# Attention, routed experts, context attention and a product-key feed-forward over 32 tiles

A Trainium2 kernel in raw Bass, and a series of changes to it. Each change is traced through the code, then its result is given.

The kernel carries 32 tiles of 128 tokens through an attention step, a routed expert step, a second attention over the context and a last feed-forward that combines a dense path with a product-key path. Each engine has its own program, and explicit semaphores order everything between engines; `begin` raises some of them by one before any work is done. The last step takes the tiles in 16 pairs, indexed within a pair by `p`, and is pipelined: in one turn the engines compute the similarities, scores and exponentials of tile pair `i` while they mask, weigh and write back tile pair `i - 1`. PSUM bank `4 * p + 1` holds the similarities and later the transposed weights, and the other three banks of each `p` hold the hidden layer, the scores and the output sum. On the vector engine the class `Steps` counts same-engine dependencies on one semaphore that is cleared at each turn.

## The inputs

The reference program's inputs, by name, type and shape:

~~~text
x: float32 [32, 128, 128]
ctx_1024: float32 [32, 77, 128]
L0_xattn_Wq: float32 [128, 128]
L0_xattn_bq: float32 [128]
L0_xattn_Wk: float32 [128, 128]
L0_xattn_bk: float32 [128]
L0_xattn_Wv: float32 [128, 128]
L0_xattn_bv: float32 [128]
L0_xattn_Wo: float32 [128, 128]
L0_xattn_bo: float32 [128]
L0_ffn_Wg: float32 [128, 16]
L0_ffn_w1: float32 [16, 128, 512]
L0_ffn_w2: float32 [16, 512, 128]
L1_ffn_W_up: float32 [512, 128]
L1_ffn_W_down: float32 [128, 512]
L1_ffn_W_q: float32 [512, 128]
L1_ffn_keys: float32 [4, 64, 2, 64]
L1_ffn_down_embed: float32 [512, 128]
L1_ffn_up_embed: float32 [512, 128]
~~~

## The kernel

This version passes the check below. Parts that the changes do not touch are left out, as marked.

~~~python
from contextlib import ExitStack
import numpy as np
import concourse.bass as bass
from concourse import mybir
F32 = mybir.dt.float32
BF16 = mybir.dt.bfloat16
U32 = mybir.dt.uint32
ALU = mybir.AluOpType
ACT = mybir.ActivationFunctionType
AXX = mybir.AxisListType.X
P = 128
D = 128
NT = 32
BT = 4
NB = NT // BT
NI = NB // 2
TK = 77
HEADS_A = 16
DH = D // HEADS_A
KJ = TK // HEADS_A
KA = KJ * HEADS_A
NE = 16
CAP = NT * P // NE
F = 512
FC = F // P
NBUF = 4
HP = 4
NK = 64
TOP = 8
PE_N = 512
XI = PE_N // NK
LATE = 4
SUMS = TOP + (TOP - 1) * LATE
DENSE = XI * NK
WIDE = DENSE + SUMS
HD = 1
EPS = 1e-5
MASKED = -1e30
DUMP = NT * P
class Steps:
    def __init__(self, eng, sem):
        self.eng, self.sem, self.n = eng, sem, 0
    def turn(self):
        self.eng.sem_clear(self.sem)
        self.n = 0
    def mark(self, ins):
        ins.then_inc(self.sem, 1)
        self.n += 1
        return self.n
    def need(self, n):
        self.eng.wait_ge(self.sem, n)
    def __call__(self, ins):
        self.need(self.mark(ins))
def program(nc, a):
    with ExitStack() as ctx:
        def sb(name, shape, dt=F32):
            return ctx.enter_context(nc.sbuf_tensor(f"{name}_sb", shape, dt))
        def sem(name):
            return ctx.enter_context(nc.semaphore(name))
        bank = [ctx.enter_context(nc.psum_tensor(f"bank{n}", [P, 512], F32)) for n in range(8)]
# ... lines 61 to 187 left out
        def load_expert(eng, e, b):
            eng.dma_start(w1[b][:, :], a["w1"][bass.ds(e, 1), :, :].rearrange("o m f -> m (o f)")).then_inc(w_in[b], 16)
            eng.dma_start(w2[b][:, :, :], a["w2"][bass.ds(e, 1), :, :].rearrange("o (c f) m -> f (o c) m", c=FC)
                          ).then_inc(w_in[b], 16)
        x_rows = a["x"].rearrange("b t d -> t b d")
        out_rows = a["out"].rearrange("b t d -> t b d")
        def begin(eng, sems, by=1):
            for s in sems:
                eng.sem_inc(s, by)
        def hold(eng, s, value):
            eng.wait_ge(s, value)
            eng.sem_inc(held, 1)
        @block.sync
        def _(sp):
            begin(sp, (*x_in, *xe_in, *y_out, *xt_in), 16)
            for t, name in ((wk_t, "wk_t"), (wv_t, "wv_t"), (wq, "wq"), (wo_t, "wo_t")):
                sp.dma_start(t[:, :], a[name]).then_inc(wts_a, 16)
            with sp.Fori(0, NI) as i:
                for p in two:
                    sp.wait_ge(x_in[p], 16 + 32 * i)
                    sp.dma_start(x_all[:, bass.ds(i * 2 * BT + p * BT, BT), :],
                                 x_rows[:, bass.ds(i * 2 * BT + p * BT, BT), :]).then_inc(x_in[p], 16)
                    sp.dma_start(ctx_t[:, bass.ds(i * 2 * BT + p * BT, BT), :],
                                 a["ctx_t"][:, bass.ds(i * 2 * BT + p * BT, BT), :]).then_inc(x_in[p], 16)
            for p in two:
                sp.wait_ge(scattered[p], 16 * BT * NI)
            def experts(i, more):
                for b in range(NBUF):
                    sp.wait_ge(xe_in[b], 16 + 16 * i)
                    sp.wait_ge(xet_mm, 1 + NBUF * i)
                    sp.dma_start(xe[b][:, :, :],
                                 a["slots"][bass.ds(i * NBUF * CAP + b * CAP, CAP), :].rearrange("(s p) d -> p s d", p=P)
                                 ).then_inc(xe_in[b], 16)
                for b in range(NBUF):
                    sp.wait_ge(y_ready, 1 + NBUF * i + b + 1)
                    sp.dma_start(a["made"][bass.ds(i * NBUF * CAP + b * CAP, CAP), :].rearrange("(s p) d -> p s d", p=P),
                                 ye[b % 2][:, :, :]).then_inc(y_out[b % 2], 16)
                    if more:
                        load_expert(sp, i * NBUF + NBUF + b, b)
            with sp.Fori(0, NE // NBUF - 1) as i:
                experts(i, True)
            experts(NE // NBUF - 1, False)
            def load_d(i):
                for p in two:
                    sp.wait_ge(up_mm, 1 + 2 * i)
                    sp.wait_ge(xt_in[p], 16 + 16 * i)
                    sp.dma_start(xt[p][:, :], x3_t[:, bass.ds(i * 2 + p, 1), :].rearrange("d o t -> d (o t)")
                                 ).then_inc(xt_in[p], 16)
            def store_d(i):
                for p in two:
                    sp.wait_ge(x4_ready, 1 + 2 * i + p + 1)
                    sp.dma_start(out_rows[:, bass.ds(i * 2 + p, 1), :],
                                 x_all[:, bass.ds(i * 2 + p, 1), :]).then_inc(stored[p], 16)
            sp.wait_ge(xt3_ready, 1 + NB)
            load_d(0)
            load_d(1)
            with sp.Fori(2, NT // 2) as i:
                load_d(i)
                store_d(i - 2)
            store_d(NT // 2 - 2)
            store_d(NT // 2 - 1)
            for p in two:
                sp.wait_ge(stored[p], 16 * (NT // 2))
        @block.gpsimd
        def _(pool):
# ... lines 253 to 282 left out
            def root(ready, dst, src, done):
                pool.wait_ge(*ready)
                pool.tensor_tensor(dst, src, minus_half[:, 0:BT], ALU.pow).then_inc(done, 1)
            with pool.Fori(0, NI) as i:
# ... lines 287 to 290 left out
                for p in two:
                    hold(pool, rows_ready, 2 * i + p + 1)
                    for t in range(BT):
                        pool.indirect_dma_start(out=a["slots"], out_offset=bass.IndirectOffsetOnAxis(
                            ap=scatter_row[p][:, t:t + 1], axis=0), in_=xh[p][:, t, :], in_offset=None
                        ).then_inc(scattered[p], 16)
                for p in two:
# ... lines 298 to 301 left out
            def gathers(i):
                for p in two:
                    pool.wait_ge(x2_ready, 1 + 2 * i)
                    pool.tensor_copy(made_row[p][:, :], gather_row[:, bass.ds(i * 2 * BT + p * BT, BT)]).then_inc(made_row_ready, 1)
                    hold(pool, made_row_ready, 2 * i + p + 1)
                    for t in range(BT):
                        pool.indirect_dma_start(out=yg[p][:, t, :], out_offset=None, in_=a["made"],
                                                in_offset=bass.IndirectOffsetOnAxis(
                            ap=made_row[p][:, t:t + 1], axis=0)
                        ).then_inc(gathered[p], 16)
            def roots_c(i, after):
                for q in two:
                    root((cstat_ready, 4 * i + after + q + 1),
                         rstd[q][:, :],
                         (ve3 if after else ve)[q][:, :], crstd_ready)
# ... lines 317 to 323 left out
            def sums(i):
                for p in two:
                    pool.wait_ge(near_ready, 2 * i + p + 1)
                    pool.tensor_tensor(vv[p][:, :, 0:DENSE].rearrange("p h (i j) -> p h i j", i=XI),
                                       near[p][:, :, 2 * TOP:3 * TOP].unsqueeze(3).broadcast_to([P, HP, XI, NK]),
                                       sim_y[p][:, :, :].unsqueeze(2).broadcast_to([P, HP, XI, NK]),
                                       ALU.add).then_inc(vv_ready, 1)
            def weigh_p(j):
                for p in two:
                    pool.wait_ge(score_ready, 1 + 2 * j + p + 1)
                    pool.wait_ge(masked_ready, 2 * j + p + 1)
                    pool.tensor_tensor(pp[p][:, HD:HP, :], pp[p][:, HD:HP, :],
                                       score[p][:, :].unsqueeze(1).broadcast_to([P, HP - HD, WIDE]),
                                       ALU.mult).then_inc(weigh_pool, 1)
            sums(0)
            with pool.Fori(1, NT // 2) as i:
                weigh_p(i - 1)
                sums(i)
            weigh_p(NT // 2 - 1)
        @block.scalar
        def _(act):
            begin(act, (xht_ready, at_ready, xet_ready, cpt_ready, score_ready, h1_ready, xt3_ready))
            for t, src in ((bq[:, :], a["bq"].rearrange("(e o) -> e o", o=1)), (bk[:, :], a["bk"].rearrange("(e o) -> e o", o=1)),
                           (bv[:, :], a["bv"].rearrange("(e o) -> e o", o=1)), (wg[:, :], a["wg"]),
                           (bo_rows[:, :], a["bo"].rearrange("(o e) -> o e", o=1).broadcast_to([KA, D]))):
                act.dma_start(t, src).then_inc(wts_a, 16)
            act.dma_start(wq1[:, :, :], a["w_q"].rearrange("(c q) d -> q c d", q=P)).then_inc(wts_z, 16)
            act.dma_start(keys1[:, :, :], a["keys"]).then_inc(wts_z, 16)
            for b in range(NBUF):
                load_expert(act, b, b)
            act.dma_start(ctx_nat[:, :, :], a["ctx"].rearrange("b k d -> k b d")).then_inc(ctx_in, 16)
            for t, src in ((w_up_t[:, :], a["w_up_t"]), (w_down_t[:, :, :], a["w_down_t"].rearrange("(c i) d -> i c d", c=FC)),
                           (down_t[:, :], a["down_t"]), (up_e[:, :, :], a["up_e"].rearrange("(c i) d -> i c d", c=FC))):
                act.dma_start(t, src).then_inc(wts_d, 16)
            def copy(done, dst, src):
                act.activation(dst, src, ACT.Copy).then_inc(done, 1)
            with act.Fori(0, NI) as i:
                def each(ready, work, k=1):
                    for p in two:
                        act.wait_ge(ready, 2 * i + p + 1)
                        work(p)
                each(xnt_mm, lambda p: copy(xnt_ready, xn_t[p][:, :, :], bank[4 * p + 2][:, :].rearrange("p (b t) -> p b t", b=BT)))
                def g_out(p):
                    act.activation(gk[p][:, :, :], bank[4 * p + 1][:, 0:BT * KA].rearrange("p (b k) -> p b k", b=BT), ACT.Copy)
                    copy(g_ready, ck[p][:, :, :], bank[4 * p + 1][0:1, BT * KA:2 * BT * KA].rearrange("p (b k) -> p b k", b=BT))
                each(g_mm, g_out)
                each(shift_ready, lambda p: act.activation(attn[p][:, :, :], attn[p][:, :, :], ACT.Exp, scale=DH ** -0.5
                                                           ).then_inc(exp_ready, 1))
                each(at_mm, lambda p: copy(at_ready, attn_t[p][:, :, :], bank[4 * p + 3][0:KA, :].rearrange("p (b t) -> p b t", b=BT)))
                each(xht_mm, lambda p: copy(xht_ready, xn_t[p][:, :, :], bank[4 * p + 2][:, :].rearrange("p (b t) -> p b t", b=BT)))
                each(lshift_ready, lambda p: act.activation(lexp[p][:, :, :], lexp[p][:, :, :], ACT.Exp).then_inc(lexp_ready, 1))
            with act.Fori(0, NE // NBUF) as i:
                def slots_out(b):
                    act.wait_ge(h_mm, 1 + NBUF * i + max(b - 1, 0))
                    act.wait_ge(xet_mm, 1 + NBUF * i + b + 1)
                    copy(xet_ready, xe_t[b % 2][:, :], bank[b % 2][:, 0:CAP])
                def relu_lo(b):
                    act.wait_ge(y_mm, 1 + NBUF * i + max(b - 1, 0))
                    act.wait_ge(h_mm, 1 + NBUF * i + b + 1)
                    act.activation(he[b % 2][:, 0:2, :], bank[2 + 2 * (b % 2)][:, :].rearrange("p (c s) -> p c s", c=2),
                                   ACT.Relu).then_inc(h_lo, 1)
# ... lines 385 to 390 left out
            with act.Fori(0, NI) as i:
                def each(ready, work):
                    for p in two:
                        act.wait_ge(ready, 2 * i + p + 1)
                        work(p)
                each(cxnt_mm, lambda p: copy(cxnt_ready, xn_t[p][:, :, :], bank[4 * p][:, :].rearrange("p (b t) -> p b t", b=BT)))
                def exps(p):
                    for t in range(BT):
                        ins = act.activation(sc[p][:, t, :], sc[p][:, t, :], ACT.Exp, bias=cmax[p][:, t:t + 1],
                                             accum_out=csum[p][:, t:t + 1])
                    ins.then_inc(cexp_ready, 1)
                each(cmax_ready, exps)
                each(cpt_mm, lambda p: copy(cpt_ready, p_t[p][:, :, :], bank[4 * p + 2][0:TK, :].rearrange("p (b t) -> p b t", b=BT)))
                each(xt3_mm, lambda p: copy(xt3_ready, x3_t[:, bass.ds(i * 2 * BT + p * BT, BT), :],
                                            bank[4 * p][:, :].rearrange("p (b t) -> p b t", b=BT)))
            def front(i):
                for p in two:
                    act.wait_ge(sim_mm, 2 * i + p + 1)
                    both = bank[4 * p + 1][:, :].rearrange("p (s h k) -> p s h k", s=2, h=HP)
                    act.activation(sim_x[p][:, :, 2 * TOP:], both[:, 0], ACT.Copy)
                    copy(sim_ready, sim_y[p][:, :, :], both[:, 1])
            def hidden(i):
                for p in two:
                    act.wait_ge(up_mm, 1 + 2 * i + p + 1)
                    act.wait_ge(down_mm, 1 + 2 * i)
                    act.activation(h1[p][:, :, :], bank[4 * p][:, :].rearrange("p (c t) -> p c t", c=FC), ACT.Silu
                                   ).then_inc(h1_ready, 1)
            def silus(j, p):
                act.wait_ge(weigh_dve, 2 * j + p + 1)
                act.activation(pp[p][:, 0:HD, :], pp[p][:, 0:HD, :], ACT.Silu)
                act.wait_ge(weigh_pool, 2 * j + p + 1)
                for h in range(HD, HP):
                    ins = act.activation(pp[p][:, h, :], pp[p][:, h, :], ACT.Silu, scale=bsum[p][:, h:h + 1])
                ins.then_inc(silu_ready, 1)
            def score_out(i, p):
                act.wait_ge(score_mm, 2 * i + p + 1)
                act.activation(score[p][:, 0:PE_N], bank[4 * p + 2][:, :], ACT.Copy)
                copy(score_ready, score[p][:, PE_N:WIDE], bank[4 * p + 2][:, PE_N - 1:PE_N].broadcast_to([P, SUMS]))
            def exps(i, p):
                act.wait_ge(best_ready, 2 * i + p + 1)
                act.activation(bexp[p][:, :, :], best[p][:, :, :], ACT.Exp).then_inc(bexp_ready, 1)
                act.wait_ge(vv_ready, 2 * i + p + 1)
                act.activation(pp[p][:, :, :], vv[p][:, :, :], ACT.Exp).then_inc(pp_ready, 1)
            def turn(i, j):
                if i is not None:
                    front(i)
                for p in two:
                    if j is not None:
                        silus(j, p)
                    if i is not None:
                        score_out(i, p)
                if i is not None:
                    hidden(i)
                    for p in two:
                        if j is not None:
                            act.wait_ge(wt_mm, 2 * j + p + 1)
                        exps(i, p)
            turn(0, None)
            with act.Fori(1, NT // 2) as i:
                turn(i, i - 1)
            turn(None, NT // 2 - 1)
        @block.tensor
        def _(pe):
            begin(pe, (xet_mm, h_mm, y_mm, up_mm, down_mm))
            pe.wait_ge(consts, 1)
            pe.wait_ge(wts_z, 32)
            for s in two:
                for h in range(HP):
                    c, lo = s * 2 + h // 2, (h % 2) * NK
                    ins = pe.matmul(bank[6 + h % 2][:, c * NK:(c + 1) * NK], wq1[lo:lo + NK, c, :],
                                    keys1[lo:lo + NK, c, :], start=True, stop=True, skip_group_check=True)
# ... lines 462 to 465 left out
            with pe.Fori(0, NI) as i:
                def turn(p):
                    return 2 * i + p + 1
                for p in two:
                    pe.wait_ge(x_in[p], 16 + 32 * i + 32)
                    pe.wait_ge(loc_read, 1 + 2 * i)
                    kv = bank[4 * p][:, :].rearrange("p (v b k) -> p v b k", v=2, b=BT)
                    pe.matmul(kv[:, 0], wk_t[:, :], ctx_t[:, bass.ds(i * 2 * BT + p * BT, BT), 0:KA], start=True, stop=True)
                    pe.matmul(kv[:, 1], wv_t[:, :], ctx_t[:, bass.ds(i * 2 * BT + p * BT, BT), 0:KA], start=True, stop=True).then_inc(kv_mm, 1)
                for p in two:
                    pe.wait_ge(xn_ready, turn(p))
                    pe.wait_ge(xht_ready, 1 + 2 * i)
                    for t in range(BT):
                        ins = pe.transpose(bank[4 * p + 2][:, t * P:(t + 1) * P], xn[p][:, t, :], ident[:, :])
                    ins.then_inc(xnt_mm, 1)
                for p in two:
                    pe.wait_ge(km_ready, turn(p))
                    pe.wait_ge(x1_ready, 1 + 2 * i)
                    kf = km[p][:, :, :].rearrange("p b k -> p (b k)")
                    pe.matmul(bank[4 * p + 1][:, 0:BT * KA], wq[:, :], kf, start=True, stop=True)
                    pe.matmul(bank[4 * p + 1][0:1, BT * KA:2 * BT * KA], bq[:, :], kf, start=True, stop=True).then_inc(g_mm, 1)
                for p in two:
                    pe.wait_ge(vm_ready, turn(p))
                    pe.wait_ge(at_ready, 1 + 2 * i)
                    for t in range(BT):
                        ins = pe.matmul(bank[4 * p + 3][0:KA, t * D:(t + 1) * D], vm[p][:, t, :], wo_t[:, :], start=True, stop=True)
# ... lines 492 to 507 left out
                for p in two:
                    pe.wait_ge(at_ready, 1 + turn(p))
                    for t in range(BT):
                        ins = pe.matmul(bank[4 * p + 1][:, t * D:(t + 1) * D], attn_t[p][:, t, :], uv[p][:, t, :], start=True, stop=True)
# ... lines 512 to 517 left out
                for p in two:
                    pe.wait_ge(xht_ready, 1 + turn(p))
                    for t in range(BT):
                        ins = pe.matmul(bank[4 * p][:, t * NE:(t + 1) * NE], xn_t[p][:, t, :], wg[:, :], start=True, stop=True)
                    ins.then_inc(lg_mm, 1)
                for p in two:
# ... lines 524 to 526 left out
                    for t in range(BT - 1):
                        left = BT - 1 - t
                        pe.matmul(o[:, (t + 1) * NE:].rearrange("p (b e) -> p b e", b=left), ones_bf[:, :],
                                  onehot[p][:, t:t + 1, :].broadcast_to([P, left, NE]), start=False, stop=False)
                    pe.wait_ge(carry_ready, 1 + 2 * i + p)
                    pe.matmul(o.rearrange("p (b e) -> p b e", b=BT), ones_bf[:, :],
                              carry[:, :].unsqueeze(1).broadcast_to([P, BT, NE]), start=False, stop=True).then_inc(loc_mm, 1)
            pe.wait_ge(loc_read, 1 + NB)
            with pe.Fori(0, NE // NBUF) as i:
                def slots_t(b):
                    pe.wait_ge(xe_in[b], 16 + 16 * i + 16)
                    pe.wait_ge(xet_ready, 1 + NBUF * i + max(b - 1, 0))
                    for s in two:
                        ins = pe.transpose(bank[b % 2][:, s * P:(s + 1) * P], xe[b][:, s, :], ident[:, :])
                    ins.then_inc(xet_mm, 1)
                def hidden(b):
                    pe.wait_ge(w_in[b], 32 * i + 32)
                    pe.wait_ge(xet_ready, 1 + NBUF * i + b + 1)
                    for c in range(FC):
                        ins = pe.matmul(bank[2 + 2 * (b % 2) + c // 2][:, (c % 2) * CAP:(c % 2 + 1) * CAP],
                                        w1[b][:, c * P:(c + 1) * P], xe_t[b % 2][:, :], start=True, stop=True)
                    ins.then_inc(h_mm, 1)
                def make(b):
                    pe.wait_ge(h_lo, NBUF * i + b + 1)
                    pe.wait_ge(h_hi, NBUF * i + b + 1)
                    pe.wait_ge(y_ready, 1 + NBUF * i + max(b - 1, 0))
                    for s in two:
                        for c in range(FC):
                            ins = pe.matmul(bank[6 + b % 2][:, s * D:(s + 1) * D], he[b % 2][:, c, s * P:(s + 1) * P],
                                            w2[b][:, c, :], start=c == 0, stop=c == FC - 1)
                    ins.then_inc(y_mm, 1)
                slots_t(0)
                slots_t(1)
                hidden(0)
                hidden(1)
                for b in range(2, NBUF):
                    slots_t(b)
                    make(b - 2)
                    hidden(b)
                make(NBUF - 2)
                make(NBUF - 1)
            pe.wait_ge(y_ready, 1 + NE)
            pe.wait_ge(ctx_in, 16)
            with pe.Fori(0, NI) as i:
                def turn(p):
                    return 2 * i + p + 1
                for p in two:
                    pe.wait_ge(cxn_ready, turn(p))
                    pe.wait_ge(xt3_ready, 1 + 2 * i)
                    for t in range(BT):
                        ins = pe.transpose(bank[4 * p][:, t * P:(t + 1) * P], xn[p][:, t, :], ident[:, :])
# ... lines 578 to 590 left out
                for p in two:
                    pe.wait_ge(cpt_ready, 1 + turn(p))
                    pe.wait_ge(x3_ready, 1 + 2 * i)
                    for t in range(BT):
                        ins = pe.matmul(bank[4 * p + 3][:, t * D:(t + 1) * D], p_t[p][:, t, :],
                                        ctx_nat[:, bass.ds(i * 2 * BT + p * BT + t, 1), :].rearrange("k o d -> k (o d)"),
                                        start=True, stop=True)
                    ins.then_inc(co_mm, 1)
                for p in two:
                    pe.wait_ge(cxh_ready, turn(p))
                    for t in range(BT):
                        ins = pe.transpose(bank[4 * p][:, t * P:(t + 1) * P], xh[p][:, t, :], ident[:, :])
                    ins.then_inc(xt3_mm, 1)
            pe.wait_ge(xt3_ready, 1 + NB)
            pe.wait_ge(x3_ready, 1 + NB)
            pe.wait_ge(wts_d, 64)
            def keys_and_scores(i):
                for p in two:
                    pe.wait_ge(xt_in[p], 32 + 16 * i)
                    if i is not FIRST:
                        pe.wait_ge(sim_ready, 2 * i)
                        pe.wait_ge(wt_ready, 2 * i - 1)
                    pe.matmul(bank[4 * p + 1][:, :], xt[p][:, :], z1[:, :], start=True, stop=True).then_inc(sim_mm, 1)
                for p in two:
                    pe.wait_ge(score_ready, 1 + 2 * i)
                    pe.matmul(bank[4 * p + 2][:, :], xt[p][:, :], down_t[:, :], start=True, stop=True).then_inc(score_mm, 1)
            def up(i):
                for p in two:
                    pe.wait_ge(h1_ready, 1 + 2 * i)
                    for c in range(FC):
                        ins = pe.matmul(bank[4 * p][:, c * P:(c + 1) * P], w_up_t[:, c * P:(c + 1) * P], xt[p][:, :],
                                        start=True, stop=True)
                    ins.then_inc(up_mm, 1)
            def down(j):
                for p in two:
                    pe.wait_ge(h1_ready, 1 + 2 * j + p + 1)
                    pe.wait_ge(x4_ready, 1 + 2 * j)
                    for c in range(FC):
                        ins = pe.matmul(bank[4 * p + 3][:, 0:D], h1[p][:, c, :], w_down_t[:, c, :], start=c == 0, stop=False)
                    ins.then_inc(down_mm, 1)
            def back(j):
                for p in two:
                    pe.wait_ge(tail_ready, 2 * j + p + 1)
                    for c in range(FC):
                        for h in range(HP):
                            ins = pe.matmul(bank[4 * p + 1][:, c * P:(c + 1) * P], pp[p][:, h, c * P:(c + 1) * P], ident[:, :],
                                            is_transpose=True, start=h == 0, stop=h == HP - 1)
                    ins.then_inc(wt_mm, 1)
                for p in two:
                    pe.wait_ge(wt_ready, 1 + 2 * j + p + 1)
                    for c in range(FC):
                        ins = pe.matmul(bank[4 * p + 3][:, 0:D], w_t[p][:, c, :], up_e[:, c, :], start=False, stop=c == FC - 1)
                    ins.then_inc(out_mm, 1)
            FIRST = 0
            keys_and_scores(FIRST)
            up(FIRST)
            with pe.Fori(1, NT // 2) as i:
                keys_and_scores(i)
                down(i - 1)
                up(i)
                back(i - 1)
            down(NT // 2 - 1)
            back(NT // 2 - 1)
        @block.vector
        def _(dve):
            begin(dve, (wt_ready, loc_read, x1_ready, carry_ready, y_ready, x3_ready, x4_ready, x2_ready))
            step = Steps(dve, dve_steps)
            def blk(i, p):
                return bass.ds(i * 2 * BT + p * BT, BT)
            def tile(i, p, t):
                return bass.ds(i * 2 * BT + p * BT + t, 1)
            def x_tile(i, p, t):
                return x_all[:, tile(i, p, t), :].rearrange("p o d -> p (o d)")
            def statistics(i, p, done, ve):
                for t in range(BT):
                    ins = dve.bn_stats(bn[p][:, t, :], x_tile(i, p, t))
                step(ins)
                for t in range(BT):
                    ins = dve.bn_aggr(mv[p][:, t, :], bn[p][:, t, :])
                step(ins)
                dve.tensor_scalar(ve[p][:, :], mv[p][:, :, 1], EPS, None, ALU.add).then_inc(done, 1)
            def normalise(i, p, dst, done):
                for t in range(BT):
                    ins = dve.tensor_scalar(dst[:, t, :], x_tile(i, p, t), mv[p][:, t, 0:1], rstd[p][:, t:t + 1],
                                            ALU.subtract, ALU.mult)
                ins.then_inc(done, 1)
# ... lines 677 to 682 left out
            with dve.Fori(0, NI) as i:
                step.turn()
                def turn(p):
                    return 2 * i + p + 1
# ... lines 687 to 719 left out
                for p in two:
                    dve.wait_ge(o_mm, turn(p))
                    dve.tensor_tensor(x_all[:, blk(i, p), :], x_all[:, blk(i, p), :],
                                      bank[4 * p + 1][:, :].rearrange("p (b d) -> p b d", b=BT), ALU.add).then_inc(x1_ready, 1)
                    hold(dve, x1_ready, 1 + turn(p))
                    statistics(i, p, stat_ready, ve)
# ... lines 726 to 743 left out
                for p in two:
                    dve.wait_ge(oh_ready, turn(p))
                    dve.wait_ge(loc_mm, turn(p))
                    step(dve.tensor_reduce(ohsum[:, :], onehot[p][:, :, :].rearrange("p b e -> p e b"), AXX, ALU.add))
                    dve.tensor_tensor(carry[:, :], carry[:, :], ohsum[:, :], ALU.add).then_inc(carry_ready, 1)
                    dve.wait_ge(carry_ready, 1 + turn(p))
                    dve.tensor_tensor(place[p][:, :, :], onehot[p][:, :, :],
                                      bank[4 * p][:, 256:256 + BT * NE].rearrange("p (b e) -> p b e", b=BT),
                                      ALU.mult).then_inc(loc_read, 1)
                    dve.wait_ge(loc_read, 1 + turn(p))
                    step(dve.tensor_reduce(loc[p][:, :], place[p][:, :, :], AXX, ALU.add))
                    step(dve.tensor_scalar(valid[p][:, :], loc[p][:, :], float(CAP), None, ALU.is_lt))
# ... lines 756 to 767 left out
            with dve.Fori(0, NE // NBUF) as i:
                def relu_hi(b):
                    dve.wait_ge(y_mm, 1 + NBUF * i + max(b - 1, 0))
                    dve.wait_ge(h_mm, 1 + NBUF * i + b + 1)
                    dve.tensor_scalar(he[b % 2][:, 2:4, :], bank[3 + 2 * (b % 2)][:, :].rearrange("p (c s) -> p c s", c=2),
                                      0.0, None, ALU.max).then_inc(h_hi, 1)
                def rows_out(b):
                    dve.wait_ge(y_mm, 1 + NBUF * i + b + 1)
                    dve.wait_ge(y_out[b % 2], 16 + 32 * i + 16 * (b // 2))
                    dve.tensor_copy(ye[b % 2][:, :, :], bank[6 + b % 2][:, 0:CAP].rearrange("p (s d) -> p s d", s=2)
                                    ).then_inc(y_ready, 1)
                relu_hi(0)
                relu_hi(1)
# ... lines 781 to 785 left out
            with dve.Fori(0, NI) as i:
                step.turn()
                def turn(p):
                    return 2 * i + p + 1
                for p in two:
                    dve.wait_ge(gathered[p], 16 * BT * i + 16 * BT)
                    for t in range(BT):
                        ins = dve.scalar_tensor_tensor(out=x_tile(i, p, t), in0=yg[p][:, t, :], scalar=gate[:, tile(i, p, t)],
                                                       in1=x_tile(i, p, t), op0=ALU.mult, op1=ALU.add)
                    ins.then_inc(x2_ready, 1)
                    hold(dve, x2_ready, 1 + turn(p))
                    statistics(i, p, cstat_ready, ve)
                for p in two:
# ... lines 799 to 810 left out
                for p in two:
                    dve.wait_ge(co_mm, turn(p))
                    for t in range(BT):
                        ins = dve.scalar_tensor_tensor(out=x_tile(i, p, t), in0=bank[4 * p + 3][:, t * D:(t + 1) * D],
                                                       scalar=csum[p][:, t:t + 1], in1=x_tile(i, p, t), op0=ALU.mult, op1=ALU.add)
                    ins.then_inc(x3_ready, 1)
                    hold(dve, x3_ready, 1 + turn(p))
                    statistics(i, p, cstat_ready, ve3)
                for p in two:
                    dve.wait_ge(crstd_ready, 4 * i + 2 + p + 1)
                    normalise(i, p, xh[p], cxh_ready)
            def masks(j):
                for p in two:
                    dve.wait_ge(bexp_ready, 2 * j + p + 1)
                    step(dve.tensor_reduce(bsum[p][:, :], bexp[p][:, :, :], AXX, ALU.add))
                    summed = step.mark(dve.reciprocal(bsum[p][:, :], bsum[p][:, :]))
                    dve.wait_ge(pp_ready, 2 * j + p + 1)
                    for h in range(HP):
                        ins = dve.scalar_tensor_tensor(out=pp[p][:, h, :], in0=vv[p][:, h, :], scalar=best[p][:, h, TOP - 1:TOP],
                                                       in1=pp[p][:, h, :], op0=ALU.is_ge, op1=ALU.mult)
                    ins.then_inc(masked_ready, 1)
                    step.need(summed)
                    dve.wait_ge(masked_ready, 2 * j + p + 1)
                    dve.wait_ge(score_ready, 1 + 2 * j + p + 1)
                    for h in range(HD):
                        ins = dve.scalar_tensor_tensor(out=pp[p][:, h, :], in0=pp[p][:, h, :], scalar=bsum[p][:, h:h + 1],
                                                       in1=score[p][:, :], op0=ALU.mult, op1=ALU.mult)
                    ins.then_inc(weigh_dve, 1)
            def tails(j, p):
                dve.wait_ge(silu_ready, 2 * j + p + 1)
                step(dve.tensor_reduce(tail[p][:, :], pp[p][:, :, DENSE:WIDE], mybir.AxisListType.XY, ALU.add))
                dve.tensor_tensor(pp[p][:, 0, PE_N - 1:PE_N], pp[p][:, 0, PE_N - 1:PE_N], tail[p][:, :], ALU.add
                                  ).then_inc(tail_ready, 1)
            def weights_out(j, p):
                dve.wait_ge(wt_mm, 2 * j + p + 1)
                dve.tensor_copy(w_t[p][:, :, :], bank[4 * p + 1][:, :].rearrange("p (c t) -> p c t", c=FC)).then_inc(wt_ready, 1)
            def tops(i, p):
                hold(dve, sim_ready, 2 * i + p + 1)
                for h in range(HP):
                    ins = dve.max(sim_x[p][:, h, TOP:2 * TOP], sim_x[p][:, h, 2 * TOP + XI:])
                others = step.mark(ins)
                for h in range(HP):
                    ins = dve.max(top_y[p][:, h, :], sim_y[p][:, h, :])
                step.need(others)
                for h in range(HP):
                    ins = dve.max(sim_x[p][:, h, 0:TOP], sim_x[p][:, h, TOP:2 * TOP + XI])
                step(ins)
                step(dve.tensor_tensor(most[p][:, :], sim_x[p][:, :, 0], top_y[p][:, :, 0], ALU.add))
                near_n = dve.tensor_tensor(near[p][:, :, :], sim_x[p][:, :, 0:3 * TOP],
                                           most[p][:, :].unsqueeze(2).broadcast_to([P, HP, 3 * TOP]), ALU.subtract)
                near_n.then_inc(near_ready, 1)
                dve.wait_ge(near_ready, 2 * i + p + 1)
                for dst, at in ((pair[p][:, :, :], 0), (vv[p][:, :, DENSE:WIDE], TOP)):
                    dve.tensor_tensor(dst[:, :, 0:TOP], near[p][:, :, at:at + 1].broadcast_to([P, HP, TOP]), top_y[p][:, :, :], ALU.add)
                    ins = dve.tensor_tensor(dst[:, :, TOP:SUMS].rearrange("p h (r c) -> p h r c", c=LATE),
                                            near[p][:, :, at + 1:at + TOP].unsqueeze(3).broadcast_to([P, HP, TOP - 1, LATE]),
                                            top_y[p][:, :, 0:LATE].unsqueeze(2).broadcast_to([P, HP, TOP - 1, LATE]), ALU.add)
                step(ins)
                for h in range(HP):
                    ins = dve.max(best[p][:, h, :], pair[p][:, h, :])
                ins.then_inc(best_ready, 1)
            def turn(i, j):
                step.turn()
                if j is not None:
                    masks(j)
                for p in two:
                    if i is not None:
                        tops(i, p)
                    if j is not None:
                        tails(j, p)
                if j is not None:
                    for p in two:
                        weights_out(j, p)
                    for p in two:
                        dve.wait_ge(out_mm, 2 * j + p + 1)
                        xs = x_all[:, bass.ds(2 * j + p, 1), :].rearrange("p o d -> p (o d)")
                        dve.tensor_tensor(xs, xs, bank[4 * p + 3][:, 0:D], ALU.add).then_inc(x4_ready, 1)
            turn(0, None)
            with dve.Fori(1, NT // 2) as i:
                turn(i, i - 1)
            turn(None, NT // 2 - 1)
def kernel(**inputs):
    from concourse import bacc
    from concourse.bass_utils import run_bass_kernel_spmd
    i = {name: np.asarray(value) for name, value in inputs.items()}
    keys = i["L1_ffn_keys"].transpose(2, 0, 3, 1)
    keys = keys.reshape(2, HP // 2, 2 * NK, NK).reshape(HP, P, NK).transpose(1, 0, 2)
    arrays = {
        "x": i["x"], "ctx": i["ctx_1024"], "ctx_t": i["ctx_1024"].transpose(2, 0, 1),
# ... lines 900 to 907 left out
    args = {name: nc.dram_tensor(name, value.shape, F32, kind="ExternalInput").ap() for name, value in arrays.items()}
    args["out"] = nc.dram_tensor("out", (NT, P, D), F32, kind="ExternalOutput").ap()
    args["slots"] = nc.dram_tensor("slots", (DUMP + NT * P, D), F32, kind="Internal").ap()
    args["made"] = nc.dram_tensor("made", (NE * CAP, D), F32, kind="Internal").ap()
# ... lines 912 to 914 left out
~~~

## The check

Each version is built for the chip and then run in the instruction-level simulator with its race detector on. The run must end, and the outputs must be finite and agree with the reference within bounds. A version can fail by a data race (a PSUM bank conflict among them), a semaphore race, a deadlock, NaN or inf, wrong values, a read of memory that it has not written, or a refusal by the build. The simulator fills memory that was never written with NaN and refuses most reads of bytes that still belong to an earlier tile.

## Change 1, to the kernel above

~~~diff
--- before.py
+++ after.py
@@ -342,7 +342,7 @@
             weigh_p(NT // 2 - 1)
         @block.scalar
         def _(act):
-            begin(act, (xht_ready, at_ready, xet_ready, cpt_ready, score_ready, h1_ready, xt3_ready))
+            begin(act, (xht_ready, at_ready, xet_ready, cpt_ready, wt_ready, score_ready, h1_ready, xt3_ready))
             for t, src in ((bq[:, :], a["bq"].rearrange("(e o) -> e o", o=1)), (bk[:, :], a["bk"].rearrange("(e o) -> e o", o=1)),
                            (bv[:, :], a["bv"].rearrange("(e o) -> e o", o=1)), (wg[:, :], a["wg"]),
                            (bo_rows[:, :], a["bo"].rearrange("(o e) -> o e", o=1).broadcast_to([KA, D]))):
@@ -409,7 +409,6 @@
                     both = bank[4 * p + 1][:, :].rearrange("p (s h k) -> p s h k", s=2, h=HP)
                     act.activation(sim_x[p][:, :, 2 * TOP:], both[:, 0], ACT.Copy)
                     copy(sim_ready, sim_y[p][:, :, :], both[:, 1])
-            def hidden(i):
                 for p in two:
                     act.wait_ge(up_mm, 1 + 2 * i + p + 1)
                     act.wait_ge(down_mm, 1 + 2 * i)
@@ -426,6 +425,9 @@
                 act.wait_ge(score_mm, 2 * i + p + 1)
                 act.activation(score[p][:, 0:PE_N], bank[4 * p + 2][:, :], ACT.Copy)
                 copy(score_ready, score[p][:, PE_N:WIDE], bank[4 * p + 2][:, PE_N - 1:PE_N].broadcast_to([P, SUMS]))
+            def weights_out(j, p):
+                act.wait_ge(wt_mm, 2 * j + p + 1)
+                copy(wt_ready, w_t[p][:, :, :], bank[4 * p + 1][:, :].rearrange("p (c t) -> p c t", c=FC))
             def exps(i, p):
                 act.wait_ge(best_ready, 2 * i + p + 1)
                 act.activation(bexp[p][:, :, :], best[p][:, :, :], ACT.Exp).then_inc(bexp_ready, 1)
@@ -439,11 +441,10 @@
                         silus(j, p)
                     if i is not None:
                         score_out(i, p)
-                if i is not None:
-                    hidden(i)
-                    for p in two:
-                        if j is not None:
-                            act.wait_ge(wt_mm, 2 * j + p + 1)
+                for p in two:
+                    if j is not None:
+                        weights_out(j, p)
+                    if i is not None:
                         exps(i, p)
             turn(0, None)
             with act.Fori(1, NT // 2) as i:
@@ -604,17 +605,14 @@
             pe.wait_ge(xt3_ready, 1 + NB)
             pe.wait_ge(x3_ready, 1 + NB)
             pe.wait_ge(wts_d, 64)
-            def keys_and_scores(i):
+            def front(i):
                 for p in two:
                     pe.wait_ge(xt_in[p], 32 + 16 * i)
-                    if i is not FIRST:
-                        pe.wait_ge(sim_ready, 2 * i)
-                        pe.wait_ge(wt_ready, 2 * i - 1)
+                    pe.wait_ge(wt_ready, 1 + 2 * i - 2 * (i is not FIRST))
                     pe.matmul(bank[4 * p + 1][:, :], xt[p][:, :], z1[:, :], start=True, stop=True).then_inc(sim_mm, 1)
                 for p in two:
                     pe.wait_ge(score_ready, 1 + 2 * i)
                     pe.matmul(bank[4 * p + 2][:, :], xt[p][:, :], down_t[:, :], start=True, stop=True).then_inc(score_mm, 1)
-            def up(i):
                 for p in two:
                     pe.wait_ge(h1_ready, 1 + 2 * i)
                     for c in range(FC):
@@ -628,8 +626,10 @@
                     for c in range(FC):
                         ins = pe.matmul(bank[4 * p + 3][:, 0:D], h1[p][:, c, :], w_down_t[:, c, :], start=c == 0, stop=False)
                     ins.then_inc(down_mm, 1)
-            def back(j):
-                for p in two:
+            def back(i, j):
+                for p in two:
+                    if i is not None:
+                        pe.wait_ge(sim_ready, 2 * i + p + 1)
                     pe.wait_ge(tail_ready, 2 * j + p + 1)
                     for c in range(FC):
                         for h in range(HP):
@@ -642,18 +642,16 @@
                         ins = pe.matmul(bank[4 * p + 3][:, 0:D], w_t[p][:, c, :], up_e[:, c, :], start=False, stop=c == FC - 1)
                     ins.then_inc(out_mm, 1)
             FIRST = 0
-            keys_and_scores(FIRST)
-            up(FIRST)
+            front(FIRST)
             with pe.Fori(1, NT // 2) as i:
-                keys_and_scores(i)
                 down(i - 1)
-                up(i)
-                back(i - 1)
+                front(i)
+                back(i, i - 1)
             down(NT // 2 - 1)
-            back(NT // 2 - 1)
+            back(None, NT // 2 - 1)
         @block.vector
         def _(dve):
-            begin(dve, (wt_ready, loc_read, x1_ready, carry_ready, y_ready, x3_ready, x4_ready, x2_ready))
+            begin(dve, (loc_read, x1_ready, carry_ready, y_ready, x3_ready, x4_ready, x2_ready))
             step = Steps(dve, dve_steps)
             def blk(i, p):
                 return bass.ds(i * 2 * BT + p * BT, BT)
@@ -824,6 +822,7 @@
                     dve.wait_ge(bexp_ready, 2 * j + p + 1)
                     step(dve.tensor_reduce(bsum[p][:, :], bexp[p][:, :, :], AXX, ALU.add))
                     summed = step.mark(dve.reciprocal(bsum[p][:, :], bsum[p][:, :]))
+                for p in two:
                     dve.wait_ge(pp_ready, 2 * j + p + 1)
                     for h in range(HP):
                         ins = dve.scalar_tensor_tensor(out=pp[p][:, h, :], in0=vv[p][:, h, :], scalar=best[p][:, h, TOP - 1:TOP],
@@ -841,9 +840,6 @@
                 step(dve.tensor_reduce(tail[p][:, :], pp[p][:, :, DENSE:WIDE], mybir.AxisListType.XY, ALU.add))
                 dve.tensor_tensor(pp[p][:, 0, PE_N - 1:PE_N], pp[p][:, 0, PE_N - 1:PE_N], tail[p][:, :], ALU.add
                                   ).then_inc(tail_ready, 1)
-            def weights_out(j, p):
-                dve.wait_ge(wt_mm, 2 * j + p + 1)
-                dve.tensor_copy(w_t[p][:, :, :], bank[4 * p + 1][:, :].rearrange("p (c t) -> p c t", c=FC)).then_inc(wt_ready, 1)
             def tops(i, p):
                 hold(dve, sim_ready, 2 * i + p + 1)
                 for h in range(HP):
@@ -879,8 +875,6 @@
                     if j is not None:
                         tails(j, p)
                 if j is not None:
-                    for p in two:
-                        weights_out(j, p)
                     for p in two:
                         dve.wait_ge(out_mm, 2 * j + p + 1)
                         xs = x_all[:, bass.ds(2 * j + p, 1), :].rearrange("p o d -> p (o d)")
~~~

The `w_t` copy moves to the scalar engine, `hidden` folds into its `front`, the tensor engine's phases are reordered, and `masks` splits its loop. Two things are to be checked: whether scalar reads of `bank[4 * p + 1]` finish before `front` or `back` overwrites it, and whether the waits on `up_mm`, `h1_ready` and `wt_ready` can all be met in the new order.

The scalar engine's `front(i)` copies both halves of `bank[4 * p + 1]` and then issues the Silus that raise `h1_ready`. The tensor engine runs `down(i - 1)` before `front(i)`, and `down` waits for `h1_ready` at `1 + 2 * j + p + 1`. The Trainium skill's page "PSUM — Partial Sum Buffer" gives the scalar engine a strict FIFO queue, so those Silus stand behind the similarity copies. The `w_t` copies of pair i - 2 are counted by the `wt_ready` wait at 2i - 1. `back(i, j)` waits for `sim_ready` at `2 * i + p + 1`. Each overwrite follows its reads.

In the first turn `score_ready`, `h1_ready` and `wt_ready` stand at 1 from `begin`, so `up_mm` reaches 3 and both Silus run. Later, `up_mm` needs `score_ready` and `h1_ready` at 1 + 2i, both from scalar turn i - 1. `down(i - 1)` needs `x4_ready` at 2i - 1, fed by the `back` before it. `weights_out(j, p)` follows both `silus`, which feed `tail_ready` and then `wt_mm`. For `p = 1` it also follows `exps(i, 0)`, whose `best_ready` and `vv_ready` come from `tops(i, 0)` and `sums(i)`, and neither of these needs `wt_ready` of pair i - 1. Each of these waits can be met.

Verdict: it passes the check.

Result: the version passed the check.

## Change 2, on top of change 1

~~~diff
--- before.py
+++ after.py
@@ -828,7 +828,8 @@
                         ins = dve.scalar_tensor_tensor(out=pp[p][:, h, :], in0=vv[p][:, h, :], scalar=best[p][:, h, TOP - 1:TOP],
                                                        in1=pp[p][:, h, :], op0=ALU.is_ge, op1=ALU.mult)
                     ins.then_inc(masked_ready, 1)
-                    step.need(summed)
+                step.need(summed)
+                for p in two:
                     dve.wait_ge(masked_ready, 2 * j + p + 1)
                     dve.wait_ge(score_ready, 1 + 2 * j + p + 1)
                     for h in range(HD):
~~~

In `masks`, the multiply by `bsum` and `score` moves to a third loop over `p`, behind a single `step.need(summed)`. Two things are to be checked: whether the last value of `summed` covers the reciprocals of both `bsum` buffers, and whether each `masked_ready` wait in the new loop still orders the multiply after the masked write of the same `pp[p]`.

`masks(j)` is the first work after `step.turn()`, which clears `dve_steps`. The first loop marks the reduction of `bsum[0]` as 1, its reciprocal as 2, the reduction of `bsum[1]` as 3 and its reciprocal as 4. The masking loop marks nothing, so `summed` is 4 at `step.need(summed)`. Four increments need all four instructions, and both reciprocals are complete before the third loop reads them.

`masked_ready` gets one increment per `p`, from the masking instruction of the last head, so two per turn. The Trainium skill's page "PSUM — Partial Sum Buffer" says that the vector engine's queue is strict FIFO and that engine-attached updates fire on completion. The count 2j + 1 therefore stands for `pp[0]` and 2j + 2 for `pp[1]`, which are the values the new loop waits for. It rewrites head 0 only; `weigh_p` takes heads 1 to 3.

`weigh_dve` for `p = 0` now follows `pp_ready` at 2j + 2. `exps(j, 1)` raises that in scalar turn j, before `silus(j, 0)` in turn j + 1, so this later increment does not make the scalar engine wait on itself.

Verdict: it passes the check.

Result: the version passed the check.

## Change 3, on top of change 2

~~~diff
--- before.py
+++ after.py
@@ -822,7 +822,6 @@
                     dve.wait_ge(bexp_ready, 2 * j + p + 1)
                     step(dve.tensor_reduce(bsum[p][:, :], bexp[p][:, :, :], AXX, ALU.add))
                     summed = step.mark(dve.reciprocal(bsum[p][:, :], bsum[p][:, :]))
-                for p in two:
                     dve.wait_ge(pp_ready, 2 * j + p + 1)
                     for h in range(HP):
                         ins = dve.scalar_tensor_tensor(out=pp[p][:, h, :], in0=vv[p][:, h, :], scalar=best[p][:, h, TOP - 1:TOP],
~~~

In `masks`, the `bsum` reduction and reciprocal rejoin the masking of `pp` in one loop over `p`, and the multiply loop stays separate. Two things are to be checked: whether masking `pp[0]` before the `bexp_ready` wait for `p = 1` leaves every engine able to proceed, and whether the one `step.need(summed)` after the loop covers both reciprocals into `bsum`.

`masks(j)` now waits for `bexp_ready` and `pp_ready` at 2j + 1, masks `pp[0]`, and then waits for both at 2j + 2. Scalar turn j supplies them: `exps(j, 0)`, then `weights_out(j - 1, 1)`, then `exps(j, 1)`; for j = 0 there is no `weights_out`. Those last two need `wt_mm` at 2j, `best_ready` at 2j + 2 and `vv_ready` at 2j + 2. `wt_mm` rests on `tails(j - 1, 1)` and `best_ready` on `tops(j, 1)`, both in the vector turn before `masks(j)`. `vv_ready` comes from `sums(j)`, which the pool engine runs before `weigh_p(j)`. Nothing in `masks(j)` feeds these, so the second pair of waits is met. `weigh_dve` is first needed by `silus(j, 0)`, in scalar turn j + 1.

The marks in the merged loop are 1 and 2 for `p = 0` and 3 and 4 for `p = 1`; masking raises `masked_ready` and leaves `dve_steps` alone. `summed` is 4 after the loop. `step.need(summed)` passes only when both reciprocals are in `bsum`, ahead of the multiply loop.

Verdict: it passes the check.

Result: the version passed the check.

## Change 4, to the kernel above

~~~diff
--- before.py
+++ after.py
@@ -829,7 +829,8 @@
                         ins = dve.scalar_tensor_tensor(out=pp[p][:, h, :], in0=vv[p][:, h, :], scalar=best[p][:, h, TOP - 1:TOP],
                                                        in1=pp[p][:, h, :], op0=ALU.is_ge, op1=ALU.mult)
                     ins.then_inc(masked_ready, 1)
-                    step.need(summed)
+                step.need(summed)
+                for p in two:
                     dve.wait_ge(masked_ready, 2 * j + p + 1)
                     dve.wait_ge(score_ready, 1 + 2 * j + p + 1)
                     for h in range(HD):
~~~

In `masks`, `step.need(summed)` moves out of the loop over `p`, and the multiply by `bsum` and `score` gets a loop of its own. Two things are to be checked: whether the last `summed` covers the reciprocals of both `bsum` buffers before either is read, and whether the later `weigh_dve` increments still let `silus` and the engines behind it proceed.

After `step.turn()` the loop in `masks(j)` marks a reduction and a reciprocal per `p`: 1 and 2 for `bsum[0]`, 3 and 4 for `bsum[1]`. The masking instructions raise `masked_ready` and add no mark. `summed` holds 4 when the loop ends, and all four increments must have arrived for `step.need(summed)` to pass, so neither multiply reads an unfinished reciprocal.

`weigh_dve` at 2j + 1 now comes after `pp_ready` at 2j + 2. `exps(j, 1)` raises that in scalar turn j, behind `wt_mm` at 2j, `best_ready` at 2j + 2 and `vv_ready` at 2j + 2. These come from `back(j - 1)`, `tops(j, 1)` and `sums(j)`, and none of them needs `masks(j)`. The first reader of the later increment is `silus(j, 0)` in scalar turn j + 1.

From there `silu_ready` lets `tails(j, p)` run, `tail_ready` lets `back(j)` run, and `wt_mm` releases `exps(j + 1, p)`. `tops(j + 1, 0)`, which stands before `tails(j, 0)`, needs `sim_ready` from the scalar `front(j + 1)`, issued ahead of `silus(j, 0)`. The chain closes forwards.

Verdict: it passes the check.

Result: the version passed the check.

## Change 5, to the kernel above

~~~diff
--- before.py
+++ after.py
@@ -824,6 +824,7 @@
                     dve.wait_ge(bexp_ready, 2 * j + p + 1)
                     step(dve.tensor_reduce(bsum[p][:, :], bexp[p][:, :, :], AXX, ALU.add))
                     summed = step.mark(dve.reciprocal(bsum[p][:, :], bsum[p][:, :]))
+                for p in two:
                     dve.wait_ge(pp_ready, 2 * j + p + 1)
                     for h in range(HP):
                         ins = dve.scalar_tensor_tensor(out=pp[p][:, h, :], in0=vv[p][:, h, :], scalar=best[p][:, h, TOP - 1:TOP],
~~~

In `masks`, the reductions and reciprocals into `bsum` run for both values of `p` before a second loop masks and multiplies `pp`. Two things are to be checked: whether the `bexp_ready` wait for `p = 1` can be met before any masking of this turn is done, and whether `summed`, read in the second loop, covers the reciprocal of each `bsum[p]`.

The first loop of `masks(j)` waits for `bexp_ready` at 2j + 1 and 2j + 2. Scalar turn j issues `exps(j, 0)` and `exps(j, 1)`; in front of the second stand waits for `vv_ready` at 2j + 1, `wt_mm` at 2j and `best_ready` at 2j + 2. `vv_ready` comes from `sums(j)`, which the pool engine runs before `weigh_p(j)`. `wt_mm` rests on `tails(j - 1, 1)`, and `best_ready` on `tops(j, 1)`, both in the vector turn that precedes `masks(j)`. No `masked_ready` or `weigh_dve` of this turn is among them, so `bexp_ready` reaches 2j + 2 with `pp` still unmasked.

The marks since `step.turn()` are 1 and 2 for `bsum[0]` and 3 and 4 for `bsum[1]`. The second loop adds none, so `summed` reads 4 in both of its passes. `step.need(summed)` then holds the multiply of `pp[0]` as well as that of `pp[1]` until both reciprocals are complete. In each pass the wait for `masked_ready` at 2j + p + 1 still stands between the masking of `pp[p]` and the multiply.

Verdict: it passes the check.

Result: the version passed the check.
